# A change to a kernel

A Trainium2 kernel in raw Bass. Each change is traced through the code before it is run; then its result is given, and at the end why.

## The inputs

From the reference program:

~~~python
kernel_name = 'mk_gnn_resnorm_d4_gnn_r16_5ee241'
~~~

The reference program's inputs, by name, type and shape:

~~~text
x: float32 [6250, 16]
src: int32 [200000]
dst: int32 [200000]
edge_attr_16: float32 [200000, 16]
edge_attr_8: float32 [200000, 8]
edge_type_8: int32 [200000]
node_vec1: float32 [6250, 1]
L0_gnn_W_msg: float32 [16, 256]
L0_gnn_b_msg: float32 [256]
L0_gnn_W_attn: float32 [16, 256]
L0_gnn_b_attn: float32 [256]
L1_gnn_W1: float32 [8, 16, 16]
L1_gnn_root1: float32 [16, 16]
L1_gnn_b1: float32 [16]
L1_gnn_W2: float32 [8, 16, 16]
L1_gnn_root2: float32 [16, 16]
L1_gnn_b2: float32 [16]
L2_gnn_W_msg_tp: float32 [16, 8, 16]
L2_gnn_W_msg_lin: float32 [16, 16]
L2_gnn_W_upd_tp: float32 [16, 16, 16]
L2_gnn_W_upd_lin: float32 [16, 16]
L3_gnn_edge_w: float32 [3, 8, 256]
L3_gnn_edge_b: float32 [3, 256]
L3_gnn_root_w: float32 [3, 16, 16]
L3_gnn_root_b: float32 [3, 16]
L3_gnn_bn_gamma: float32 [2, 16]
L3_gnn_bn_beta: float32 [2, 16]
L3_gnn_pred_w: float32 [16, 16]
L3_gnn_pred_b: float32 [16]
~~~

## The kernel

This version passes the check below. Parts that the changes do not touch are left out, as marked.

~~~python
from contextlib import ExitStack
import concourse.bass as bass
from concourse import mybir
F32 = mybir.dt.float32
I32 = mybir.dt.int32
I16 = mybir.dt.int16
BF16 = mybir.dt.bfloat16
F32R = mybir.dt.float32r
ALU = mybir.AluOpType
ACT = mybir.ActivationFunctionType
X = mybir.AxisListType.X
N, D = 6250, 16
EDGES, E = 200000, 200704
NP, NJ, JT = 6272, 56, 49
CH, T = 128, 1568
C2 = D * D
U0 = 4
LASTS = 49
TB0, NB0 = 8, 196
TB, NB = 28, 56
BIG = 1e30
# ... lines 22 to 29 stand in the diff
class Signal:
    def __init__(self, sem):
        self.sem, self.given, self.taken = sem, 0, 0
    def up(self, n=1):
        self.given += n
        return self.sem, n
    def now(self):
        return self.sem, self.given
    def next(self, n=1):
        self.taken += n
        return self.sem, self.taken
class Since:
    def __init__(self, sem):
        self.sem, self.base = sem, 0
    def at(self, n):
        return self.sem, n + self.base
class Blk:
# ... lines 47 to 52 left out
    def exists(self):
        return not isinstance(self.i, int) or 0 <= self.u * self.i + self.k < self.n
    def on(self, d):
        return Blk(self.i, self.k + d, self.n, self.tb, self.u)
    def count(self, per, more):
        return self.i * (self.u * per) + (self.k * per + more)
    def slot(self, per, more):
        return self.i * per + more
    def cols(self):
        return bass.ds(self.i * (self.u * self.tb) + self.k * self.tb, self.tb)
def due(count):
    return not isinstance(count, int) or count > 0
def loop(eng, body, n, tb, first=None, last=None, u=2, tail=1):
    if first:
        first(Blk(0, 0, n, tb, u))
    for k in range(u):
        body(Blk(0, k, n, tb, u))
    with eng.Fori(1, n // u - tail) as i:
        for k in range(u):
            body(Blk(i, k, n, tb, u))
    for i in range(n // u - tail, n // u):
        for k in range(u):
            body(Blk(i, k, n, tb, u))
    if last:
        last(Blk(n // u - 1, u - 1, n, tb, u))
def bc(ap, n, at):
    x = ap.unsqueeze(at)
    shape = list(x.shape)
    shape[at] = n
    return x.to_broadcast(shape)
def flat(ap):
    return ap.rearrange("p j f -> p (j f)")
def program(nc, io, out):
    ctx = ExitStack()
    with ctx:
        def sem(name):
            return ctx.enter_context(nc.semaphore(name))
        def signal(name):
            return Signal(sem(name))
        def sb(name, shape, dt=F32, c=ctx):
            return c.enter_context(nc.sbuf_tensor(name, shape, dt))
        def dram(name, shape, dt=F32):
            return nc.dram_tensor(name, shape, dt, kind="Internal").ap()
        V, S, PE, PO, SP = nc.vector, nc.scalar, nc.tensor, nc.gpsimd, nc.sync
# ... lines 97 to 99 left out
        pick_a = dram("pick_a", (T, 128), I16)
        pick_b = dram("pick_b", (T, 128), I16)
# ... lines 102 to 107 left out
        keep = sb("keep", [CH, T + 1])
# ... lines 109 to 113 left out
        before = sb("chain_mask", [CH, CH])
# ... lines 115 to 129 left out
        PS = ctx.enter_context(nc.psum_tensor("PS", [128, 8, 512], F32))
        xT_ps = PS[:, 0:2, :].rearrange("p b c -> p (b c)")[:, 0:896]
        prod_ps = PS[:, 2:4, :].rearrange("p b c -> p (b c)")[:, 0:896]
        vd, pd = signal("vector_done"), signal("pool_done")
# ... lines 134 to 203 left out
        def setup_pool():
# ... lines 205 to 216 left out
            PO.affine_select(out=ident[:, :], in_=ident[:, :], compare_op=ALU.not_equal, fill=1.0,
                             base=0, pattern=[[-1, 128]], channel_multiplier=1).then_inc(*consts.up())
            PO.affine_select(out=down[0][:, :], in_=down[0][:, :], compare_op=ALU.not_equal, fill=1.0,
                             base=-1, pattern=[[1, 128]], channel_multiplier=-1).then_inc(*consts.up())
            PO.affine_select(out=down[1][:, :], in_=down[1][:, :], compare_op=ALU.not_equal, fill=1.0,
                             base=127, pattern=[[128, 128]], channel_multiplier=-1).then_inc(*consts.up())
            PO.affine_select(out=valid[:, :], in_=valid[:, :], compare_op=ALU.is_ge, fill=0.0,
                             base=N - 1, pattern=[[-128, NJ]], channel_multiplier=-1).then_inc(*consts.up())
            PO.affine_select(out=group_mask[:, :], in_=group_mask[:, :], compare_op=ALU.is_ge, fill=0.0,
                             base=0, pattern=[[-16, 8]], channel_multiplier=1).then_inc(*pd.up())
            PO.wait_ge(*pd.now())
            PO.affine_select(out=group_mask[:, :], in_=group_mask[:, :], compare_op=ALU.is_ge, fill=0.0,
                             base=15, pattern=[[16, 8]], channel_multiplier=-1).then_inc(*consts.up())
# ... lines 230 to 377 left out
        L = ExitStack()
        def pair(name):
            return [sem(f"{name}{k}") for k in TWO]
# ... lines 381 to 412 left out
        def l0_sync():
# ... lines 414 to 427 left out
            def store_sums(b):
# ... lines 429 to 436 left out
            def first(b):
# ... lines 438 to 440 left out
            def body(b):
# ... lines 442 to 463 left out
        def l0_tensor():
            def weigh(b, n, message):
# ... lines 466 to 469 left out
                for r in TWO:
                    row = 32 * (2 * (n % 2) + r)
                    mm = PE.matmul(PS[0:CH, 4 * message + 2 * (n % 2) + r, 0:C2], efT[b.k][row:row + D + 1, n // 2, :],
# ... lines 473 to 648 left out
        def chain_tensor():
            for k in TWO:
                for c in range(3):
                    of = last_s[:, c - 1, 128 * k:128 * k + 128] if c else last_m[:, 128 * k:128 * k + 128]
# ... lines 653 to 719 left out
        L = ExitStack()
        rb = [sb(f"rb{k}", [128, 7, 2 * C2], F32, L) for k in range(7)]
# ... lines 722 to 792 left out
        def times_tensor():
            PE.wait_ge(*bd_up.next())
            PE.wait_ge(*xT_up.next())
            for k in range(7):
                mm = PE.matmul(PS[:, 2 + k // 4, 128 * (k % 4):128 * (k % 4) + 128],
# ... lines 798 to 816 left out
        norm = sb("norm", [CH, T])
        L2 = ExitStack()
        L = ExitStack()
# ... lines 820 to 828 left out
        more = sb("more", [CH, 2, 8], F32, L)
# ... lines 830 to 845 left out
        def coef_pool():
            PO.wait_ge(*lg_clear.next(2))
            PO.affine_select(out=lt[:, :], in_=lt[:, :], compare_op=ALU.is_gt, fill=0.0,
                             base=0, pattern=[[1, CH]], channel_multiplier=-1).then_inc(*lg_up.up())
            PO.affine_select(out=gt[:, :], in_=gt[:, :], compare_op=ALU.is_gt, fill=0.0,
                             base=0, pattern=[[-1, CH]], channel_multiplier=1).then_inc(*lg_up.up())
# ... lines 852 to 860 left out
        def coef_vector():
            V.memset(lt[:, :], 1.0).then_inc(*lg_clear.up())
            V.memset(gt[:, :], 1.0).then_inc(*lg_clear.up())
            V.memset(norm[:, :], 0.0).then_inc(*vd.up())
            for k, of in enumerate((first_of, last_of)):
                V.tensor_scalar(dg[k][:, :], ident[0:CH, 0:CH], of[:, 0:1], None, ALU.mult).then_inc(*v2t.up())
            V.tensor_scalar(isf[:, :], dstf[:, :], first_of[:, 0:1], None, ALU.is_equal).then_inc(*vd.up())
            V.tensor_scalar(isl[:, :], dstf[:, :], last_of[:, 0:1], None, ALU.is_equal).then_inc(*vd.up())
# ... lines 869 to 879 left out
            for k, (row, of) in enumerate(((fr, last_of), (fr, first_of), (lr, last_of), (lr, first_of))):
                V.tensor_scalar(q_[k][:, :], row[:, :], of[:, 0:1], None, ALU.is_equal).then_inc(*vd.up())
# ... lines 882 to 886 left out
            for r in range(8):
                cr = coef_sb[:, :, r]
                V.wait_ge(*vd.now())
                V.tensor_scalar(cnt[:, :], ty[:, :], float(r), None, ALU.is_equal).then_inc(*vd.up())
                V.wait_ge(*vd.now())
                V.tensor_tensor_scan(cnt[:, :], keep[:, 0:T], cnt[:, :], 0.0, ALU.mult, ALU.add).then_inc(*vd.up())
# ... lines 893 to 899 left out
            V.nop().then_inc(*v2t.up())
            V.wait_ge(*t2v.next(2))
            V.tensor_copy(more[:, :, :], PS[0:CH, 2:4, 0:8]).then_inc(*vd.up())
            for r in range(8):
# ... lines 904 to 911 left out
                V.scalar_tensor_tensor(out=cnt[:, :], in0=ty[:, :], scalar=float(r), in1=cr,
                                       op0=ALU.is_equal, op1=ALU.mult).then_inc(*vd.up())
                V.wait_ge(*vd.now())
                V.tensor_tensor(norm[:, :], norm[:, :], cnt[:, :], ALU.add).then_inc(*vd.up())
            V.wait_ge(*vd.now())
            V.tensor_scalar(norm[:, :], norm[:, :], 1.0, None, ALU.max).then_inc(*vd.up())
            V.wait_ge(*vd.now())
            V.reciprocal(norm[:, :], norm[:, :]).then_inc(*vd.up())
            V.wait_ge(*vd.now())
            for r in range(8):
                V.scalar_tensor_tensor(out=coef_sb[:, :, r], in0=ty[:, :], scalar=float(r), in1=norm[:, :],
                                       op0=ALU.is_equal, op1=ALU.mult).then_inc(*co_up.up())
# ... lines 924 to 932 left out
        parts = sb("parts", [128, 2, KT, A9 * D], F32R)
        pick = sb("pick", [128, KT], F32)
        pick_row = sb("pick_row", [128, 1], F32)
# ... lines 936 to 941 left out
        iota_up, before_ps, patch_in, patch_up, patch_out = (signal("iota"), signal("sums_before"), signal("patches_got"),
                                                             signal("patches"), signal("patches_put"))
        def conv_constants_pool():
            PO.iota(pick[:, :], pattern=[[128, KT]], base=0, channel_multiplier=1,
                    allow_small_or_imprecise_dtypes=True).then_inc(*iota_up.up())
            PO.iota(gi[:, :], pattern=[[1, 8]], base=0, channel_multiplier=0,
                    allow_small_or_imprecise_dtypes=True).then_inc(*iota_up.up())
        def conv_constants_vector():
# ... lines 950 to 952 left out
            V.tensor_reduce(pick_row[:, :], gi[:, :], X, ALU.add).then_inc(*vd.up())
        conv_constants_pool()
        conv_constants_vector()
        def split_vector(x):
            big_ = tn[:, 0:JT, :].rearrange("p (a c) f -> p c a f", c=KT)
            src_ = x[:, 0:JT, :].rearrange("p (a c) f -> p c a f", c=KT)
# ... lines 959 to 965 left out
            for c in range(KT):
                V.tensor_copy(parts[:, 0, c, :].rearrange("p (a f) -> p a f", a=A9), big_[:, c, :, :]).then_inc(*vd.up())
                V.tensor_tensor(parts[:, 1, c, :].rearrange("p (a f) -> p a f", a=A9), src_[:, c, :, :],
                                big_[:, c, :, :], ALU.subtract).then_inc(*vd.up())
            V.wait_ge(*vd.now())
        def expand_sync(R, table, rows, weights, always):
# ... lines 972 to 975 left out
            for k in range(7):
                n = min(JT - 8 * k, 8)
                SP.wait_ge(*tab_up.next())
                SP.nop(nofuse=True)
# ... lines 980 to 982 left out
        def expand_vector(R, wide, rows):
            V.wait_ge(*every_up.next(16 * 8 * (R - 7)))
            for q in range(8):
                V.tensor_scalar(wide[:, q, :], every[:, 0:R, :].rearrange("p r o -> p (r o)"),
                                group_mask[:, q:q + 1], None, ALU.mult).then_inc(*wide_up.up())
            turn_vector()
            for k in range(7):
                at = 4 * (k % 2)
                V.wait_ge(*tab_ps.next())
                V.tensor_copy(rows[:, 8 * k:8 * k + 8, :].rearrange("p (q s) n -> p q (s n)", s=2),
                              PS[:, at:at + 4, 0:2 * R * D]).then_inc(*tab_up.up())
        def expand_tensor(R, x, wide):
# ... lines 995 to 997 left out
            for k in range(7):
# ... lines 999 to 1001 left out
                for q in range(4):
                    mm = PE.matmul(PS[:, at + q, 0:2 * R * D], xT[:, 128 * k:128 * k + 128],
                                   wide[:, 2 * q:2 * q + 2, :].rearrange("p s n -> p (s n)"))
                mm.then_inc(*tab_ps.up())
        def expand_nodes(name, x, weights, always=None, split=True):
            R = 9 if always is not None else 8
            table = table9 if always is not None else table8
            L = ExitStack()
            wide = sb(f"{name}wide", [128, 8, R * D], F32, L)
            rows = sb(f"{name}rows", [128, NJ, R * D], F32, L)
            expand_vector(R, wide, rows)
            expand_sync(R, table, rows, weights, always)
            expand_tensor(R, x, wide)
            if split:
                split_vector(x)
            nc.all_engine_barrier()
            L.close()
# ... lines 1019 to 1289 stand in the diff
                PO.wait_ge(*patch_up.next())
                PO.nop(nofuse=True)
                PO.indirect_dma_start(sums, bass.IndirectOffsetOnAxis(ap=patch_sum[:, 0:1], axis=0),
                                      patch_g[:, 0:D], None, bounds_check=lim_s, oob_is_err=False)\
                    .then_inc(*patch_out.up(16))
                PO.wait_ge(*patch_out.now())
                PO.nop(nofuse=True)
                for j in range(JT):
                    PO.indirect_dma_start(agg[:, j, :], None, sums,
                                          bass.IndirectOffsetOnAxis(ap=end_idx[:, j:j + 1], axis=0)).then_inc(s_agg, 16)
            def patch_vector():
                V.wait_ge(*patch_in.next(16))
                V.wait_ge(*before_ps.next())
                V.tensor_tensor(patch_g[:, 0:D], patch_g[:, 0:D], PS[0:CH, 0, 0:D], ALU.add).then_inc(*patch_up.up())
                V.wait_ge(*patch_up.now())
            patch_tensor()
            patch_pool()
# ... lines 1307 to 1309 left out
        def conv_by_source():
            L = ExitStack()
            G = TB // 4
            ix = [sb(f"mix{k}", [CH, TB], I32, L) for k in TWO]
            yg = [sb(f"myg{k}", [CH, TB, 8 * D], F32, L) for k in TWO]
            co = [sb(f"mco{k}", [CH, TB, 8], F32, L) for k in TWO]
            msg = [sb(f"mmsg{k}", [CH, TB, D], F32, L) for k in TWO]
# ... lines 1317 to 1321 left out
            hot = [sb(f"hot{k}", [CH, A7], BF16, L) for k in range(8)]
            io8 = sb("io8", [CH, 8], F32, L)
            mkb = sb("mkb", [CH, TB, 8], BF16, L)
            iob = sb("iob", [CH, A7], I16, L)
# ... lines 1326 to 1328 left out
            m_ix, m_g, m_co = pair("m_ix"), pair("m_g"), pair("m_co")
# ... lines 1330 to 1334 left out
            def first_pool():
                PO.iota(io8[:, :], pattern=[[1, 8]], base=0, channel_multiplier=0,
                        allow_small_or_imprecise_dtypes=True).then_inc(*m_iota.up())
                PO.iota(iob[:, :], pattern=[[1, A7]], base=0, channel_multiplier=0,
# ... lines 1339 to 1346 left out
            def m_sync():
                def load_ix(b):
                    if due(n := b.slot(16 * TB, 0)):
                        SP.wait_ge(m_g[b.k], n)
                        SP.nop(nofuse=True)
                    SP.dma_start(ix[b.k][:, :], dst_cols[:, b.cols()]).then_inc(m_ix[b.k], 16)
                    if due(n := b.on(-2).count(2, 1)):
                        SP.wait_ge(c_rd, n)
                        SP.nop(nofuse=True)
                    SP.dma_start(co[b.k][:, :, :], ea8_c[:, b.cols(), :]).then_inc(m_co[b.k], 16)
                def body(b):
                    if b.on(1).exists():
                        load_ix(b.on(1))
                loop(SP, body, NB, TB, first=load_ix)
            def m_pool():
                def gather(b):
                    PO.wait_ge(m_ix[b.k], b.slot(16, 16))
                    if due(n := b.on(-1).count(2, 0)):
                        PO.wait_ge(c_rd, n)
                    PO.nop(nofuse=True)
# ... lines 1367 to 1371 left out
            def m_tensor():
                def spread(b, q):
                    PE.wait_ge(c_lhs, b.count(3 * G, 3 * q + 3))
                    for r in range(4):
                        PE.wait_ge(c_hot, b.count(TB, 4 * q + r + 1))
                        for part in range(3):
                            for k in TWO:
                                mm = PE.matmul(PS[:, 6 + k, 0:A7 // 2], lhs[(G * b.k + q) % 2][:, r, part, :],
                                               hot[4 * ((G * b.k + q) % 2) + r][:, k * A7 // 2:(k + 1) * A7 // 2],
                                               start=False, stop=False)
                        mm.then_inc(c_ag, 1)
                def body(b):
# ... lines 1384 to 1393 left out
            def m_scalar():
                def body(b):
                    S.wait_ge(c_mk, b.count(1, 1))
                    if due(n := b.on(-1).count(3 * G, 0)):
                        S.wait_ge(c_lhs, n)
                    S.activation(mkx[b.k][:, :, :, :].rearrange("p t a f -> p (t a) f"),
                                 bc(mkb[:, :, :].rearrange("p t a -> p (t a)"), D, 2), ACT.Copy).then_inc(c_mkx, 1)
                    S.wait_ge(c_rd, b.count(2, 2))
                    if due(n := b.count(4, 0)):
                        S.wait_ge(c_ms, n)
                    S.activation(ms[:, :, :], msg[b.k][:, :, :], ACT.Silu, scale=(D * 8) ** -0.5).then_inc(c_ms, 1)
                    for n in range(3):
                        if n:
                            S.wait_ge(c_m3, b.count(2, n))
                        else:
                            S.wait_ge(c_ms, b.count(4, 1))
                        S.activation(m3[b.k][:, :, n, :], ms[:, :, :], ACT.Copy).then_inc(c_ms, 1)
                loop(S, body, NB, TB)
            def m_vector():
# ... lines 1413 to 1417 left out
                def scale_rows(b):
                    V.wait_ge(m_co[b.k], b.slot(16, 16))
                    V.wait_ge(m_g[b.k], b.slot(16 * TB, 16 * TB))
                    prods = yg[b.k][:, :, :].rearrange("p t (r o) -> p t r o", r=8)
                    V.tensor_tensor(prods, prods, bc(co[b.k][:, :, :], D, 3), ALU.mult).then_inc(c_rd, 1)
                def add_up(b):
                    V.wait_ge(c_rd, b.count(2, 1))
                    if due(n := b.on(-1).count(4, 0)):
                        V.wait_ge(c_ms, n)
                    V.tensor_reduce(msg[b.k][:, :, :], yg[b.k][:, :, :].rearrange("p t (r o) -> p t o r", r=8),
                                    X, ALU.add).then_inc(c_rd, 1)
# ... lines 1429 to 1431 left out
                def scatter_operands(b, q):
# ... lines 1433 to 1438 left out
                    for n in range(3):
                        V.tensor_tensor(lhs[(G * b.k + q) % 2][:, :, n, :].rearrange("p t (a f) -> p t a f", a=8),
                                        mkx[b.k][:, 4 * q:4 * q + 4, :, :],
                                        bc(m3[b.k][:, 4 * q:4 * q + 4, n, :], 8, 2), ALU.mult).then_inc(c_lhs, 1)
                    for r in range(4):
                        if due(m := b.count(TB, 4 * q + r - 7)):
                            V.wait_ge(c_ag, m)
                        V.tensor_scalar(hot[4 * ((G * b.k + q) % 2) + r][:, :], iob[:, :], bst[:, 4 * q + r:4 * q + r + 1], None,
                                        ALU.is_equal).then_inc(c_hot, 1)
                def body(b):
# ... lines 1449 to 1589 left out
        def update_tensor():
            PE.wait_ge(*wu_in.next(16))
            for j in range(0, NJ, 2):
                PE.wait_ge(*v2t.next())
                for k in range(4):
                    mm = PE.transpose(PS[:, 0, 128 * k:128 * k + 128], zu[:, 128 * k:128 * k + 128], ident[:, :])
                mm.then_inc(*t2v.up())
                PE.wait_ge(*v2t.next())
                for k in range(4):
                    mm = PE.matmul(PS[:, 4 + k // 2, (j // 2) * D:(j // 2) * D + D], zuT[:, k, :], wu[:, k % 2, :],
# ... lines 1600 to 1707 left out
def kernel(**inputs):
# ... lines 1709 to 1714 left out
    for name in NAMES:
# ... lines 1716 to 1719 left out
        if name == "edge_attr_16":
            turned = np.zeros((T // 4, 4, 32, CH), arr.dtype)
# ... lines 1722 to 1735 left out
~~~

## The check

Each version is built for the chip and then run in the instruction-level simulator with its race detector on. The run must end, and the outputs must be finite and agree with the reference within bounds. A version can fail by a data race, a semaphore race, a deadlock, NaN or inf, wrong values, a read of memory that it has not written, or a refusal by the build. The simulator fills memory that was never written with NaN and refuses most reads of bytes that still belong to an earlier tile. The race detector takes semaphore waits and drains, with what follows from them, as order. Queue order serves between TensorE's matmuls and transposes, except in the row-tile case below; on another engine it does not order a compute instruction's write after an earlier compute instruction's read, whatever the distance. It also counts as data races, when nothing orders them, two engines on one PSUM bank and 32-partition quadrant, reads included; two matmuls from different row tiles of one tiling mode into one bank and quadrant; and two Pool instructions in which different Q7 cores both read or both write the same 16 partitions, the cores being counted from each operand's start partition. A wait on an engine's compute instruction covers its earlier compute instructions. Most reads of SBUF or PSUM bytes last written under another tensor's name are refused, padding included.

## Change 1, to the kernel above

~~~diff
--- before.py
+++ after.py
@@ -22,8 +22,8 @@
 SKIP = 1 << 20
 A7 = 784
 TBC, NBC = 56, 28
-NG, HG = 36, 5
-HALF = ((0, 3), (3, 5))
+NG, HG = 24, 8
+NPK = TBC - NG
 A9, KT = 7, 7
 EPS = 1e-5
 TWO = range(2)
@@ -1019,271 +1019,362 @@
         c_ix, c_co, c_st = pair("c_ix"), pair("c_co"), pair("c_st")
         h_ra, h_rb = pair("h_ra"), pair("h_rb")
         c_ix, c_co, c_st, h_ra, h_rb = ([Since(x) for x in two_] for two_ in (c_ix, c_co, c_st, h_ra, h_rb))
-        c_sc, c_tr, c_msg, c_run = Since(sem("c_sc")), Since(sem("c_tr")), Since(sem("c_msg")), Since(sem("c_run"))
-        h_oh, h_g, h_mk = Since(sem("h_oh")), Since(sem("h_pg")), Since(sem("h_mk"))
-        h_sel, h_cp = Since(sem("h_sel")), Since(sem("h_cp"))
+        c_sc, c_pr, c_al, c_tr, c_msg = (Since(sem(n)) for n in ("c_sc", "c_pr", "c_al", "c_tr", "c_msg"))
+        c_kp, c_cr, c_run, c_tp = (Since(sem(n)) for n in ("c_kp", "c_cr", "c_run", "c_tp"))
+        h_oh, h_cv, h_g, h_mk, h_sel = (Since(sem(n)) for n in ("h_oh", "h_cv", "h_pg", "h_mk", "h_sel"))
+        c_gs = [[Since(x) for x in pair(n)] for n in ("c_typed_rows", "c_rows")]
         LOOP = dict(n=NBC, tb=TBC)
-        def par(b, q):
-            return (HG * b.k + q) % 2
         def conv(no, name, edge, both=False):
             L = ExitStack()
             R = 9 if both else 8
             Y0 = 0 if both else NG
-            MS, TR = (1, 3) if both else (2, 2)
+            NSC, NTR = (6, 13) if both else (0, 6)
             index_c = src_c if both else typed
             table = table9 if both else table8.rearrange("n (r o) -> (n r) o", o=D)
             ix = [sb(f"{name}ix{k}", [CH, NG], I32, L) for k in TWO]
             co = [sb(f"{name}co{k}", [CH, TBC - Y0, 8], F32, L) for k in TWO]
             yr = None if both else [sb(f"{name}yr{k}", [CH, NG, D], F32, L) for k in TWO]
             yg = [sb(f"{name}yg{k}", [CH, TBC - Y0, R * D], F32, L) for k in TWO]
-            msg = [sb(f"{name}msg{k}", [CH, TBC, D], F32, L) for k in TWO]
-            run = [sb(f"{name}run{k}", [CH, TBC, D], F32, L) for k in TWO]
-            WD = [512 * (z - a) for a, z in HALF]
-            hot_ = [sb(f"{name}hot{k}", [128, KT, WD[k]], F32R, L) for k in TWO]
-            ra = [sb(f"{name}ra{k}", [128, WD[k]], I16, L) for k in TWO]
-            rb2 = [sb(f"{name}rb{k}", [128, WD[k]], I16, L) for k in TWO]
+            run = [sb(f"{name}run{k}", [CH, D, TBC], F32, L) for k in TWO]
+            turned = [sb(f"{name}turned{k}", [CH, TBC, D], F32, L) for k in TWO]
+            kp = [sb(f"{name}kp{k}", [CH, D, TBC], F32, L) for k in TWO]
+            hb = [sb(f"{name}hb{k}", [128, KT, 1024], BF16, L) for k in TWO]
+            hot_ = [sb(f"{name}hot{k}", [128, KT, 512], F32R, L) for k in TWO]
+            ra = [sb(f"{name}ra{k}", [128, 2048], I16, L) for k in TWO]
+            rb2 = [sb(f"{name}rb{k}", [128, 2048], I16, L) for k in TWO]
             mx = [dstf[0:A9 * D, 512 * k:512 * k + 512] for k in TWO]
-            c_g = pair(f"{name}_g")
+            c_g = c_gs[both]
             sums_c = sums[0:E, :].rearrange("(p t) f -> p t f", p=CH)
             def groups(b, more):
                 return b.count(HG, more)
             def some(b, first, n):
                 return bass.ds(b.i * (2 * TBC) + b.k * TBC + first, n)
+            def weighed(q):
+                bank = (6, 0)[q % 2]
+                return PS[:, bank:bank + 2, :].rearrange("p g (t c) -> p (g t) c", c=256)
             def conv_sync():
-                def load_ix(b):
-                    if due(n := b.slot(16 * NG, 0)):
-                        SP.wait_ge(c_g[b.k], n)
-                        SP.nop(nofuse=True)
-                    SP.dma_start(ix[b.k][:, :], index_c[:, some(b, 0, NG)]).then_inc(c_ix[b.k].sem, 16)
-                def load_co(b):
-                    if due(n := b.on(-2).count(1, 1)):
-                        SP.wait_ge(*c_sc.at(n))
-                        SP.nop(nofuse=True)
-                    SP.dma_start(co[b.k][:, :, :], edge[:, some(b, Y0, TBC - Y0), :]).then_inc(c_co[b.k].sem, 16)
                 def rows(b, half, from_):
-                    return from_[some(b, NG + 4 * HALF[half][0], 4 * (HALF[half][1] - HALF[half][0])), :]\
-                        .rearrange("(a t) c -> a (t c)", a=1).to_broadcast([128, WD[half]])
+                    return from_[some(b, NG + 16 * half, 16), :].rearrange("(a t) c -> a (t c)", a=1).to_broadcast([128, 2048])
                 def load_low(b, half):
-                    if due(n := b.on(-1).count(2 * KT, KT + KT * half)):
+                    if due(n := b.on(-1).count(4 * KT, 2 * KT * half + 2 * KT)):
                         SP.wait_ge(*h_oh.at(n))
                         SP.nop(nofuse=True)
                     SP.dma_start(rb2[half][:, :], rows(b, half, pick_b)).then_inc(h_rb[half].sem, 16)
                 def load_high(b, half):
-                    if due(n := groups(b.on(-1), HALF[half][1])):
+                    if due(n := groups(b.on(-1), 4 * half + 4)):
                         SP.wait_ge(*h_mk.at(n))
                         SP.nop(nofuse=True)
                     SP.dma_start(ra[half][:, :], rows(b, half, pick_a)).then_inc(h_ra[half].sem, 16)
+                def load_ix(b):
+                    if due(n := b.slot(16 * NG, 0)):
+                        SP.wait_ge(*c_g[b.k].at(n))
+                        SP.nop(nofuse=True)
+                    SP.dma_start(ix[b.k][:, :], index_c[:, some(b, 0, NG)]).then_inc(c_ix[b.k].sem, 16)
+                def load_co(b):
+                    if due(n := groups(b.on(-2), HG)):
+                        SP.wait_ge(*c_pr.at(n))
+                        SP.nop(nofuse=True)
+                        if both:
+                            SP.wait_ge(*c_sc.at(b.on(-2).count(NSC, NSC)))
+                            SP.nop(nofuse=True)
+                    SP.dma_start(co[b.k][:, :, :], edge[:, some(b, Y0, TBC - Y0), :]).then_inc(c_co[b.k].sem, 16)
                 def store_sums(b):
-                    SP.wait_ge(*c_run.at(b.count(D, D)))
+                    SP.wait_ge(*c_tp.at(b.count(1, 1)))
                     SP.nop(nofuse=True)
-                    SP.dma_start(sums_c[:, b.cols(), :], run[b.k][:, :, :]).then_inc(c_st[b.k].sem, 16)
-                def picks_ahead(nx):
-                    if nx.on(1).exists():
-                        load_low(nx.on(1), 1)
-                def picks_after(nx):
-                    if nx.on(1).exists():
-                        load_high(nx.on(1), 0)
-                    if nx.on(2).exists():
-                        load_low(nx.on(2), 0)
-                    if nx.on(1).exists():
-                        load_high(nx.on(1), 1)
+                    SP.dma_start(sums_c[:, b.cols(), :], turned[b.k][:, :, :]).then_inc(c_st[b.k].sem, 16)
                 def first(b):
-                    load_low(b, 0)
-                    load_low(b, 1)
-                    load_high(b, 0)
-                    load_high(b, 1)
-                    load_ix(b)
-                    load_ix(b.on(1))
-                    load_co(b)
-                    load_co(b.on(1))
-                    load_low(b.on(1), 0)
-                    picks_ahead(b)
-                    picks_after(b)
+                    for half in TWO:
+                        load_low(b, half)
+                        load_high(b, half)
+                    for k in TWO:
+                        load_ix(b.on(k))
+                        load_co(b.on(k))
+                    for half in TWO:
+                        load_low(b.on(1), half)
+                        load_high(b.on(1), half)
                 def body(b):
-                    if b.on(2).exists():
+                    more = b.on(2).exists()
+                    if more:
                         load_ix(b.on(2))
+                        load_low(b.on(2), 0)
                     if b.on(-1).exists():
                         store_sums(b.on(-1))
-                    if b.on(1).exists():
-                        picks_ahead(b.on(1))
-                    if b.on(2).exists():
+                    if more:
                         load_co(b.on(2))
-                    if b.on(1).exists():
-                        picks_after(b.on(1))
-                loop(SP, body, **LOOP, first=first, last=store_sums, tail=2)
+                        load_high(b.on(2), 0)
+                        load_low(b.on(2), 1)
+                        load_high(b.on(2), 1)
+                loop(SP, body, **LOOP, first=first, last=store_sums)
                 for k in TWO:
                     SP.wait_ge(*c_st[k].at(16 * NBC // 2))
             def conv_pool():
                 def gather(b):
                     PO.wait_ge(*c_ix[b.k].at(b.slot(16, 16)))
                     PO.nop(nofuse=True)
-                    if due(n := b.on(-2).count(MS, MS)):
+                    if due(n := b.on(-2).count(2, 2)):
                         PO.wait_ge(*c_msg.at(n))
                         PO.nop(nofuse=True)
                     for q in range(NG):
                         to = yg[b.k][:, q, :] if both else yr[b.k][:, q, :]
                         PO.indirect_dma_start(to, None, table, bass.IndirectOffsetOnAxis(ap=ix[b.k][:, q:q + 1], axis=0))\
-                            .then_inc(c_g[b.k], 16)
+                            .then_inc(c_g[b.k].sem, 16)
                 loop(PO, gather, **LOOP)
             def conv_tensor():
-                def pick_rows(b, n):
-                    q, third = n // 3, n % 3
-                    half = int(q >= HALF[1][0])
-                    if third == 0:
-                        PE.wait_ge(*h_oh.at(b.count(2 * KT, KT + KT * half)))
+                def pick_rows(b, q, m0, m1):
+                    if m0 == 0:
+                        PE.wait_ge(*h_cv.at(groups(b, q + 1)))
                         if due(m := groups(b, q - 1)):
                             PE.wait_ge(*h_mk.at(m))
-                    at = 512 * (q - HALF[half][0])
-                    for m in range((14 * third + 2) // 3, (14 * third + 16) // 3):
-                        mm = PE.matmul(PS[0:A9 * D, 4 + par(b, q), :], parts[:, m % 2, m // 2, :],
-                                       hot_[half][:, m // 2, at:at + 512], start=(m == 0), stop=(m == 2 * KT - 1))
-                    if third == 2:
+                    for m in range(m0, m1):
+                        mm = PE.matmul(PS[0:A9 * D, 4 + q % 2, :], parts[:, m % 2, m // 2, :],
+                                       hot_[q % 2][:, m // 2, :], start=(m == 0), stop=(m == 2 * KT - 1))
+                    if m1 == 2 * KT:
                         mm.then_inc(h_g.sem, 1)
                 def weigh_rows(b, q):
                     PE.wait_ge(*h_mk.at(groups(b, q + 1)))
                     if due(n := groups(b, q - 1)):
-                        PE.wait_ge(*h_cp.at(n))
+                        PE.wait_ge(*c_pr.at(n))
+                        if both:
+                            PE.wait_ge(*c_al.at(n))
                     for r in range(4):
-                        mm = PE.matmul(PS[:, (6, 0)[par(b, q)] + r // 2, R * D * (r % 2):R * D * (r % 2) + R * D],
-                                       mx[par(b, q)][:, 128 * r:128 * r + 128],
+                        mm = PE.matmul(weighed(q)[:, r, 0:R * D], mx[q % 2][:, 128 * r:128 * r + 128],
                                        every[0:A9 * D, 0:R, :].rearrange("p r o -> p (r o)"))
                     mm.then_inc(h_sel.sem, 1)
+                def steps(nx, b):
+                    for q in range(HG):
+                        if nx:
+                            pick_rows(nx, q, 0, 9)
+                        if q:
+                            if nx:
+                                weigh_rows(nx, q - 1)
+                        elif b:
+                            weigh_rows(b, HG - 1)
+                        if nx:
+                            pick_rows(nx, q, 9, 2 * KT)
                 def first(b):
-                    for q in range(HG):
-                        for n in range(3):
-                            pick_rows(b, 3 * q + n)
-                            if q and n == 0:
-                                weigh_rows(b, q - 1)
+                    steps(b, None)
                 def body(b):
-                    nx = b.on(1) if b.on(1).exists() else None
-                    if nx:
-                        pick_rows(nx, 0)
-                    weigh_rows(b, HG - 1)
-                    if nx:
-                        for n in range(1, 3 * HG):
-                            pick_rows(nx, n)
-                            if n > 1 and n % 3 == 0:
-                                weigh_rows(nx, n // 3 - 1)
+                    steps(b.on(1) if b.on(1).exists() else None, b)
                 loop(PE, body, **LOOP, first=first)
             def conv_scalar():
-                def copy_rows(b, q):
-                    S.wait_ge(*h_sel.at(groups(b, q + 1)))
-                    if due(n := b.on(-2).count(MS, MS)):
-                        S.wait_ge(*c_msg.at(n))
-                    at, bank = NG - Y0 + 4 * q, (6, 0)[par(b, q)]
-                    S.activation(yg[b.k][:, at:at + 4, :].rearrange("p (g t) n -> p g (t n)", g=2),
-                                 PS[0:CH, bank:bank + 2, 0:2 * R * D], ACT.Copy).then_inc(h_cp.sem, 1)
+                def widen(b, q):
+                    S.wait_ge(*h_oh.at(b.count(4 * KT, KT * (q // 2) + KT)))
+                    if due(n := groups(b, q - 1)):
+                        S.wait_ge(*h_g.at(n))
+                    at = 512 * (q % 2)
+                    S.activation(hot_[q % 2][:, :, :], hb[q // 2 % 2][:, :, at:at + 512], ACT.Copy).then_inc(h_cv.sem, 1)
+                def copy_always(b, q):
+                    if both:
+                        S.wait_ge(*h_sel.at(groups(b, q + 1)))
+                        if due(n := b.on(-2).count(2, 2)):
+                            S.wait_ge(*c_msg.at(n))
+                        S.activation(yg[b.k][:, NG + 4 * q:NG + 4 * q + 4, 8 * D:], weighed(q)[:, :, 8 * D:9 * D], ACT.Copy)\
+                            .then_inc(c_al.sem, 1)
+                def keeps(b):
+                    if due(n := b.on(-2).count(1, 1)):
+                        S.wait_ge(*c_run.at(n))
+                    S.activation(kp[b.k][:, :, 1:], bc(keep[:, some(b, 1, TBC - 1)], D, 1), ACT.Copy).then_inc(c_kp.sem, 1)
+                def turn(b):
+                    S.wait_ge(*c_run.at(b.count(1, 1)))
+                    if due(n := b.slot(16, 0)):
+                        S.wait_ge(*c_st[b.k].at(n))
+                    S.activation(turned[b.k][:, :, :], run[b.k][:, :, :].rearrange("p f t -> p t f"), ACT.Copy)\
+                        .then_inc(c_tp.sem, 1)
+                def steps(nx, b):
+                    for p in range(HG):
+                        if p < HG - 1:
+                            if nx:
+                                widen(nx, p + 1)
+                        elif nx and nx.on(1).exists():
+                            widen(nx.on(1), 0)
+                        if p == 0 and b:
+                            copy_always(b, HG - 1)
+                        if p == 1 and b and b.on(-1).exists():
+                            turn(b.on(-1))
+                        if p == 2 and b:
+                            keeps(b)
+                        if p and nx:
+                            copy_always(nx, p - 1)
                 def first(b):
-                    for q in range(HG - 1):
-                        copy_rows(b, q)
+                    widen(b, 0)
+                    steps(b, None)
                 def body(b):
-                    copy_rows(b, HG - 1)
-                    if b.on(1).exists():
-                        for q in range(HG - 1):
-                            copy_rows(b.on(1), q)
-                loop(S, body, **LOOP, first=first)
+                    steps(b.on(1) if b.on(1).exists() else None, b)
+                loop(S, body, **LOOP, first=first, last=turn)
             def conv_vector():
-                def one_hot(b, half):
-                    V.wait_ge(*h_rb[half].at(b.count(16, 16)))
-                    if due(n := groups(b.on(-1), HALF[half][1])):
-                        V.wait_ge(*h_g.at(n))
-                    for c in range(KT):
-                        V.tensor_scalar(hot_[half][:, c, :], rb2[half][:, :], pick[:, c:c + 1], None, ALU.is_equal)\
-                            .then_inc(h_oh.sem, 1)
+                def one_hot(b, j, c):
+                    if j > 3:
+                        b, j = b.on(1), j - 4
+                    if not b.exists():
+                        return
+                    if c == 0:
+                        if j % 2 == 0:
+                            V.wait_ge(*h_rb[j // 2].at(b.count(16, 16)))
+                        if due(n := groups(b, 2 * j - 2)):
+                            V.wait_ge(*h_cv.at(n))
+                    V.tensor_scalar(hb[j % 2][:, c, :], rb2[j // 2][:, 1024 * (j % 2):1024 * (j % 2) + 1024], pick[:, c:c + 1], None,
+                                    ALU.is_equal).then_inc(h_oh.sem, 1)
+                def one_hots(nx, p, n):
+                    if nx and n < 3 + p % 2:
+                        one_hot(nx, (p + 3) // 2 if p % 2 else (p + 2) // 2, n if p % 2 else 4 + n)
                 def mask(b, q):
-                    half = int(q >= HALF[1][0])
-                    if q == HALF[half][0]:
-                        V.wait_ge(*h_ra[half].at(b.count(16, 16)))
+                    if q % 4 == 0:
+                        V.wait_ge(*h_ra[q // 4].at(b.count(16, 16)))
                     V.wait_ge(*h_g.at(groups(b, q + 1)))
                     if due(n := groups(b, q - 1)):
                         V.wait_ge(*h_sel.at(n))
-                    at = 512 * (q - HALF[half][0])
-                    V.scalar_tensor_tensor(out=mx[par(b, q)][:, :], in0=ra[half][0:A9 * D, at:at + 512],
-                                           scalar=pick_row[0:A9 * D, 0:1], in1=PS[0:A9 * D, 4 + par(b, q), :],
+                    V.scalar_tensor_tensor(out=mx[q % 2][:, :], in0=ra[q // 4][0:A9 * D, 512 * (q % 4):512 * (q % 4) + 512],
+                                           scalar=pick_row[0:A9 * D, 0:1], in1=PS[0:A9 * D, 4 + q % 2, :],
                                            op0=ALU.is_equal, op1=ALU.mult).then_inc(h_mk.sem, 1)
-                def scale_rows(b):
-                    V.wait_ge(*c_co[b.k].at(b.slot(16, 16)))
-                    V.wait_ge(*h_cp.at(groups(b, HG)))
-                    if both:
-                        V.wait_ge(c_g[b.k], b.slot(16 * NG, 16 * NG))
-                    prods = yg[b.k][:, :, 0:8 * D].rearrange("p t (r o) -> p t r o", r=8)
-                    V.tensor_tensor(prods, prods, bc(co[b.k][:, :, :], D, 3), ALU.mult).then_inc(c_sc.sem, 1)
-                def add_halves(b):
+                def scale_picked(b, q):
+                    V.wait_ge(*h_sel.at(groups(b, q + 1)))
+                    if q == 0:
+                        V.wait_ge(*c_co[b.k].at(b.slot(16, 16)))
+                        if due(n := b.on(-2).count(2, 2)):
+                            V.wait_ge(*c_msg.at(n))
+                    ts = slice(NG - Y0 + 4 * q, NG - Y0 + 4 * q + 4)
+                    V.tensor_tensor(yg[b.k][:, ts, 0:8 * D].rearrange("p t (r o) -> p t r o", r=8),
+                                    weighed(q)[:, :, 0:8 * D].rearrange("p t (r o) -> p t r o", r=8),
+                                    bc(co[b.k][:, ts, :], D, 3), ALU.mult).then_inc(c_pr.sem, 1)
+                def scale_gathered(b, n):
+                    ts = slice(4 * n, 4 * n + 4)
+                    V.wait_ge(*c_g[b.k].at(b.slot(16 * NG, 64 * n + 64)))
+                    if n == 0:
+                        V.wait_ge(*c_co[b.k].at(b.slot(16, 16)))
+                    prods = yg[b.k][:, ts, 0:8 * D].rearrange("p t (r o) -> p t r o", r=8)
+                    V.tensor_tensor(prods, prods, bc(co[b.k][:, ts, :], D, 3), ALU.mult).then_inc(c_sc.sem, 1)
+                def halve(b, ts, width):
                     y = yg[b.k]
-                    V.wait_ge(*c_sc.at(b.count(1, 1)))
-                    V.tensor_tensor(y[:, :, 0:4 * D], y[:, :, 0:4 * D], y[:, :, 4 * D:8 * D], ALU.add).then_inc(c_tr.sem, 1)
-                def add_up(b):
+                    V.tensor_tensor(y[:, ts, 0:width], y[:, ts, 0:width], y[:, ts, width:2 * width], ALU.add)\
+                        .then_inc(c_tr.sem, 1)
+                def by_feature(b, ts):
+                    return run[b.k][:, :, ts].rearrange("p f t -> p t f")
+                def run_free(b):
+                    if due(n := b.on(-2).count(1, 1)):
+                        V.wait_ge(*c_tp.at(n))
+                    if due(n := b.on(-1).count(1, 1)):
+                        V.wait_ge(*c_cr.at(n))
+                def add_both(b, k):
                     y = yg[b.k]
-                    V.wait_ge(*c_tr.at(b.count(TR, 1)))
-                    V.tensor_tensor(y[:, :, 0:2 * D], y[:, :, 0:2 * D], y[:, :, 2 * D:4 * D], ALU.add).then_inc(c_tr.sem, 1)
-                    if due(n := b.on(-1).count(D, 0)):
+                    if k < 6:
+                        scale_gathered(b, k)
+                    elif k < 13:
+                        n = k - 6
+                        if n < 3:
+                            V.wait_ge(*c_sc.at(b.count(NSC, 2 * n + 2)))
+                        else:
+                            V.wait_ge(*c_pr.at(groups(b, 2 * n - 4)))
+                        halve(b, slice(8 * n, 8 * n + 8), 4 * D)
+                    elif k < 17:
+                        n = k - 13
+                        V.wait_ge(*c_tr.at(b.count(NTR, (14 * n + 21) // 8)))
+                        halve(b, slice(14 * n, 14 * n + 14), 2 * D)
+                    elif k < 19:
+                        n = k - 17
+                        V.wait_ge(*c_tr.at(b.count(NTR, 9 + 2 * n)))
+                        halve(b, slice(28 * n, 28 * n + 28), D)
+                    elif k < 21:
+                        n = k - 19
+                        V.wait_ge(*c_tr.at(b.count(NTR, 12 + n)))
+                        if n == 0:
+                            run_free(b)
+                        else:
+                            V.wait_ge(*c_al.at(groups(b, HG)))
+                        ts = slice(28 * n, 28 * n + 28)
+                        V.tensor_tensor(by_feature(b, ts), y[:, ts, 0:D], y[:, ts, 8 * D:], ALU.add).then_inc(c_msg.sem, 1)
+                    elif k == 21:
+                        carry_in(b)
+                    elif k == 22:
+                        by_destination(b)
+                def add_typed(b, k):
+                    y = yg[b.k]
+                    if k == 0:
+                        V.wait_ge(*c_g[b.k].at(b.slot(16 * NG, 16 * NG)))
+                        run_free(b)
+                        V.tensor_tensor(by_feature(b, slice(0, NG)), yr[b.k][:, :, :], bc(norm[:, some(b, 0, NG)], D, 2),
+                                        ALU.mult).then_inc(c_msg.sem, 1)
+                    elif k < 5:
+                        V.wait_ge(*c_pr.at(groups(b, 2 * k)))
+                        halve(b, slice(8 * k - 8, 8 * k), 4 * D)
+                    elif k < 7:
+                        n = k - 5
+                        V.wait_ge(*c_tr.at(b.count(NTR, 2 + 2 * n)))
+                        halve(b, slice(16 * n, 16 * n + 16), 2 * D)
+                    elif k == 7:
+                        V.wait_ge(*c_tr.at(b.count(NTR, 6)))
+                        V.tensor_tensor(by_feature(b, slice(NG, TBC)), y[:, :, 0:D], y[:, :, D:2 * D], ALU.add)\
+                            .then_inc(c_msg.sem, 1)
+                    elif k == 8:
+                        carry_in(b)
+                    elif k == 9:
+                        by_destination(b)
+                def carry_in(b):
+                    V.wait_ge(*c_msg.at(b.count(2, 2)))
+                    if due(n := b.count(1, 0)):
                         V.wait_ge(*c_run.at(n))
-                    if both:
-                        V.wait_ge(*c_tr.at(b.count(TR, 2)))
-                        V.tensor_tensor(y[:, :, 0:D], y[:, :, 0:D], y[:, :, D:2 * D], ALU.add).then_inc(c_tr.sem, 1)
-                        V.wait_ge(*c_tr.at(b.count(TR, 3)))
-                        V.tensor_tensor(msg[b.k][:, :, :], y[:, :, 0:D], y[:, :, 8 * D:], ALU.add).then_inc(c_msg.sem, 1)
-                    else:
-                        V.wait_ge(c_g[b.k], b.slot(16 * NG, 16 * NG))
-                        V.tensor_tensor(msg[b.k][:, 0:NG, :], yr[b.k][:, :, :], bc(norm[:, some(b, 0, NG)], D, 2), ALU.mult)\
-                            .then_inc(c_msg.sem, 1)
-                        V.wait_ge(*c_tr.at(b.count(TR, 2)))
-                        V.tensor_tensor(msg[b.k][:, NG:, :], y[:, :, 0:D], y[:, :, D:2 * D], ALU.add).then_inc(c_msg.sem, 1)
+                    V.scalar_tensor_tensor(out=run[b.k][:, :, 0], in0=run[1 - b.k][:, :, TBC - 1], scalar=keep[:, some(b, 0, 1)],
+                                           in1=run[b.k][:, :, 0], op0=ALU.mult, op1=ALU.add).then_inc(c_cr.sem, 1)
                 def by_destination(b):
-                    V.wait_ge(*c_msg.at(b.count(MS, MS)))
-                    if due(n := b.count(D, 0)):
-                        V.wait_ge(*c_run.at(n))
-                    if due(n := b.slot(16, 0)):
-                        V.wait_ge(*c_st[b.k].at(n))
-                    for f in range(D):
-                        V.tensor_tensor_scan(run[b.k][:, :, f], keep[:, b.cols()], msg[b.k][:, :, f],
-                                             run[1 - b.k][:, TBC - 1, f:f + 1], ALU.mult, ALU.add).then_inc(c_run.sem, 1)
+                    V.wait_ge(*c_cr.at(b.count(1, 1)))
+                    V.wait_ge(*c_kp.at(b.count(1, 1)))
+                    sums_ = run[b.k][:, :, :].rearrange("p f t -> p (f t)")
+                    V.tensor_tensor_scan(sums_, kp[b.k][:, :, :].rearrange("p f t -> p (f t)"), sums_, 0.0, ALU.mult, ALU.add)\
+                        .then_inc(c_run.sem, 1)
+                def steps(nx, b):
+                    for p in range(HG):
+                        one_hots(nx, p, 0)
+                        if b:
+                            if both:
+                                add_both(b, 3 * p)
+                            else:
+                                add_typed(b, p)
+                        one_hots(nx, p, 1)
+                        if b and both:
+                            add_both(b, 3 * p + 1)
+                        one_hots(nx, p, 2)
+                        if nx:
+                            mask(nx, p)
+                        if b and both:
+                            add_both(b, 3 * p + 2)
+                        one_hots(nx, p, 3)
+                        if p == 0:
+                            if b:
+                                scale_picked(b, HG - 1)
+                        elif nx:
+                            scale_picked(nx, p - 1)
+                    if b and not both:
+                        add_typed(b, 8)
+                        add_typed(b, 9)
                 def first(b):
-                    one_hot(b, 0)
-                    one_hot(b, 1)
-                    for q in range(HG):
-                        mask(b, q)
-                        if q == 2:
-                            one_hot(b.on(1), 0)
+                    for c in range(KT):
+                        one_hot(b, 0, c)
+                    for c in range(4):
+                        one_hot(b, 1, c)
+                    steps(b, None)
                 def body(b):
-                    nx = b.on(1) if b.on(1).exists() else None
-                    if b.on(-1).exists():
-                        by_destination(b.on(-1))
-                    if nx:
-                        mask(nx, 0)
-                        one_hot(nx, 1)
-                    scale_rows(b)
-                    if nx:
-                        mask(nx, 1)
-                    add_halves(b)
-                    if nx:
-                        mask(nx, 2)
-                    if b.on(2).exists():
-                        one_hot(b.on(2), 0)
-                    add_up(b)
-                    if nx:
-                        mask(nx, 3)
-                        mask(nx, 4)
-                loop(V, body, **LOOP, first=first, last=by_destination)
+                    steps(b.on(1) if b.on(1).exists() else None, b)
+                loop(V, body, **LOOP, first=first)
             for k in TWO:
                 V.memset(run[k][:, :, :], 0.0).then_inc(*vd.up())
+                V.memset(kp[k][:, :, 0:1], 0.0).then_inc(*vd.up())
             V.wait_ge(*vd.now())
             conv_sync()
             conv_pool()
             conv_tensor()
             conv_scalar()
             conv_vector()
-            for of, per in ((c_ix, 16), (c_co, 16), (c_st, 16)):
-                for k in TWO:
-                    of[k].base += per * NBC // 2
+            for of in c_ix + c_co + c_st:
+                of.base += 16 * NBC // 2
             for of in h_ra + h_rb:
                 of.base += 16 * NBC
-            for of, per in ((c_sc, 1), (c_tr, TR), (c_msg, MS), (c_run, D), (h_oh, 2 * KT), (h_g, HG), (h_mk, HG),
-                            (h_sel, HG), (h_cp, HG)):
+            for of in c_g:
+                of.base += 16 * NG * NBC // 2
+            for of, per in ((c_sc, NSC), (c_pr, HG), (c_al, HG * both), (c_tr, NTR), (c_msg, 2), (c_kp, 1), (c_cr, 1), (c_run, 1),
+                            (c_tp, 1), (h_oh, 4 * KT), (h_cv, HG), (h_g, HG), (h_mk, HG), (h_sel, HG)):
                 of.base += per * NBC
             nc.all_engine_barrier()
             def patch_tensor():
-                PE.matmul(PS[0:CH, 0, 0:D], before[:, :], run[1][:, TBC - 1, :]).then_inc(*before_ps.up())
+                PE.matmul(PS[0:CH, 0, 0:D], before[:, :], run[1][:, :, TBC - 1]).then_inc(*before_ps.up())
             def patch_pool():
                 PO.indirect_dma_start(patch_g[:, 0:D], None, sums,
                                       bass.IndirectOffsetOnAxis(ap=patch_sum_src[:, 0:1], axis=0)).then_inc(*patch_in.up(16))
~~~

### Trace

1. The hunks, in order.
   - Constants: `NG, HG = 24, 8`, so 24 gathered and 32 picked columns per 56-column block. `HALF` goes and `NPK` comes.
   - Semaphores: `h_cp` goes. `c_pr`, `c_al`, `c_kp`, `c_cr`, `c_tp`, `h_cv` and shared `c_gs` come.
   - Buffers: `msg` goes. `turned`, `kp` and `hb` (BF16) come; `run` becomes `[CH, D, TBC]`; `hot_` is 512 wide; `ra`/`rb2` are 2048 wide.
   - Sync: loads are per half of 16 columns; `store_sums` stores `turned`.
   - Tensor: `pick_rows` uses banks 4/5; `weigh_rows` uses banks 6–7 or 0–1 at 256-column pitch.
   - Scalar: `widen`, `copy_always`, `keeps` and `turn` replace `copy_rows`.
   - Vector: `scale_picked` reads PSUM directly; the halving is spread out; one flat scan replaces 16.
   - Bases and `patch_tensor` follow the new layout.

2. Space, `both` form, bytes per partition. Old: 288 + 3584 + 64512 + 14336 (`msg`, `run`) + 71680 (`hot_`) + 10240 = 164640. New: 192 + 3584 + 64512 + 21504 (`run`, `turned`, `kp`) + 28672 (`hb`) + 28672 (`hot_`) + 16384 = 163520. It shrinks. The other form has a 32768-byte `yg`, far below. No space fault.

3. Shapes. `from_[some(b, NG + 16 * half, 16), :]` gives 16·128 = 2048 int16 values; half 1 ends at 24+32 = 56. `weighed(q)` is `[128, 4, 256]`, and the weighed row is 144 or 128 columns, so two fit per bank. `keeps` writes 16×55. The scan covers 896 elements. All agree.

4. Operands. `scale_picked` has one PSUM input (`weighed(q)`) and one SBUF input (`co`); the Trainium skill's PSUM page allows VectorE one PSUM tensor input. `hb` holds 0/1 in BF16, exactly representable, and `widen` writes F32R by ScalarE. Nothing illegal is printed.

5. First reads of new memory. Does carry-in of block 0 read unwritten bytes? It reads `run[1][:, :, TBC - 1]`, and `V.memset(run[k][:, :, :], 0.0)` with `V.wait_ge(*vd.now())` precedes it. Column 0 of `kp` is set by memset, columns 1–55 by `keeps`, and the scan waits on `c_kp`. A zero in column 0 separates the 16 features. Closed.

6. One-hot pipeline. `first` makes j=0 with c 0..6 and j=1 with c 0..3. Step p=0 adds j=1, c 4..6; p=1 gives j=2, c 0..3; p=5 and p=6 make j=4, the next block's j=0; p=7 starts its j=1. Thus 28 increments come per block, matching `4 * KT`. At S step p=7 `widen(nx.on(1), 0)` needs the next block's first seven, issued by V at p=5 and 6. No cycle here. The `hb[0]` overwrite at j=2 waits for `h_cv` 2, the widens of q=0 and 1. Closed.

7. Tensor cycle. At q, PE runs pick(q) part one, weigh(q-1), then the rest of pick(q). For q=3: pick waits `h_cv` 4 and `h_mk` 2; weigh(2) waits `h_mk` 3 and `c_pr` 1. V at p=3 runs mask(3) after pick(3), then scale(2). At p=2, V already did mask(2) and scale(1). Each dependency points backward. At the block edge weigh(b,7) waits `c_pr` 6, given during the preceding steps. No deadlock shows.

8. Counts. `both`: 6 gathered scalings = NSC; 7+4+2 halvings = 13 = NTR. Otherwise 4+2 = 6 = NTR. `c_msg` gets 2 either way. Widening halving n=3 waits `c_pr` 2, n=6 waits 8. For `both`, k=15 (n=2) waits `c_tr` (28+21)//8 = 6, covering columns to 48, enough for 28..42. Closed.

9. Output and turning. The flat scan increments `c_run`; `turn` waits on it, and the store waits on `c_tp`. Before rewriting `turned[k]`, `turn` waits for the previous store; before rewriting `run[k]`, `run_free` waits for its turn and for the next block's carry. Closed.

10. PSUM under two readers. With `both`, ScalarE runs `S.wait_ge(*h_sel.at(groups(b, q + 1)))` and reads `weighed(q)[:, :, 8 * D:9 * D]`. VectorE runs `V.wait_ge(*h_sel.at(groups(b, q + 1)))` and reads `weighed(q)[:, :, 0:8 * D]`. Both views lie in the same two banks: 6–7 for even q, 0–1 for odd q, on all 128 partitions. Columns differ, but the Trainium skill's PSUM page makes a collision a matter of bank and quadrant, reads against reads and disjoint columns included.

11. Is one read ordered after the other by some other path? Take block 0, q=0.
    - V to S: S issues `copy_always(nx, 0)` at p=1, after `widen(nx, 2)`. That widen waits `h_oh` 14 (finished in V's step p=0) and `h_g` 1. V's `scale_picked(nx, 0)` stands at the end of its p=1, later than that 14th one-hot. S therefore does not wait for it. The `c_msg` wait in `copy_always` concerns block b-2 and is not due here.
    - S to V: before `scale_picked(nx, 0)`, V waits `h_cv` 2 (widens 0 and 1) through `one_hot(nx, 2, 0)`, and `h_g` 2 in mask(1). Pick of q=1 needs `h_cv` 2 only. S's copy stands after the third widen, so it is not covered.
    - `weigh_rows` waits on both `c_pr` and `c_al`; that orders the next write to the bank, not the two readers.
   The two reads are unordered. The same pattern holds for a middle q=3: S's copy follows widen(5), and V's scale at p=4 has waited at most for widens through pick(4).

12. Was this present before? In the removed code ScalarE alone read banks 6–7 and 0–1 in `copy_rows`, while VectorE read banks 4–5 in `mask`. The pair is new. In the `both=False` form `copy_always` does nothing, so only VectorE reads. The calls of `conv` are left out, but the `both` arm and `table9` plainly serve a conv that is run.

13. Remaining place: `patch_tensor` reads `run[1][:, :, TBC - 1]` after the barrier; block 27 uses k=1, so it is the last total. Fine.

14. Weighing: space, shapes, counts and cycles close. The one fault is two engines reading one PSUM bank and quadrant with no order, met in the first group of block 0 of the conv with `both`, on every schedule as far as ordering goes. The forecast is a data race on banks 6–7 between `copy_always` and `scale_picked`.

Verdict before the run: it fails with a data race (chance of passing: 5 in 100).

### Result

The version failed with a data race.

~~~text
PsumBankConflict: PSUM bank conflict (core 0): DVE READ(PS) and the earlier Activation READ(PS) both use PSUM bank 6, partitions 0-31, and nothing orders them: the earlier instruction is Activation instruction #1247 and engine DVE is only synchronized with Activation instructions through #1245.
Prior Instruction I-15814 : ACT Activation wait:S[h_sel]>=449 out=[dt.float32@c0yg0_set+3584:[[8064, 128], [144, 4], [1, 16]]] in=[dt.float32@PS_set+3200:[[4096, 128], [256, 4], [1, 16]], 0, 1, 0] func=ActivationFunctionType.Copy  update:S[c_al]++1
Current Instruction I-16244 : DVE TensorTensor wait:S[c_co0]>=464 out=[dt.float32@c0yg0_set+3456:[[8064, 128], [144, 4], [1, 128]]] in=[dt.float32@PS_set+3072:[[4096, 128], [256, 4], [1, 128]], dt.float32@c0co0_set+192:[[448, 128], [1, 32], [0, 16]]] op=AluOpType.mult  update:S[c_pr]++1
~~~

## Trying a fix

Steps 10 and 11 found it: Activation #1247 is `copy_always`, DVE's read is `scale_picked`, both bank 6; DVE knows Activation only through #1245. Scalar must wait on `c_pr`. Separately, `64 * n + 64` counts unordered gathers sharing one semaphore; only the full count proves rows landed.

~~~diff
--- before.py
+++ after.py
@@ -1167,4 +1167,5 @@
                     if both:
                         S.wait_ge(*h_sel.at(groups(b, q + 1)))
+                        S.wait_ge(*c_pr.at(groups(b, q + 1)))
                         if due(n := b.on(-2).count(2, 2)):
                             S.wait_ge(*c_msg.at(n))
@@ -1239,5 +1240,5 @@
                 def scale_gathered(b, n):
                     ts = slice(4 * n, 4 * n + 4)
-                    V.wait_ge(*c_g[b.k].at(b.slot(16 * NG, 64 * n + 64)))
+                    V.wait_ge(*c_g[b.k].at(b.slot(16 * NG, 16 * NG)))
                     if n == 0:
                         V.wait_ge(*c_co[b.k].at(b.slot(16, 16)))
~~~

Each `copy_always` now follows `scale_picked` of its group, and `weigh_rows` already waits for both before rewriting the bank. The widen that Vector's step p needs precedes Scalar's copy of group p - 1, also at the block edge, so no cycle appears. Full gather counts remove a second hazard and depend only on older blocks. No count or space total changes. The `both` loop body is still unrun, so some other hidden fault is the main risk. Chance of passing: 83 in 100.

The patched version passed the check.

The pass confirms that both patched waits together satisfy the check; it does not prove the gather hunk alone, and the patched version was not run on a chip. The patch cures both faults. The check asks only for an order between the two reads; Scalar's wait on `c_pr` is one way to give it. The patch gives up the overlap of `copy_always` with `scale_picked` of one group, and of `scale_gathered` with the block's gathers in flight. The `h_sel` wait left in `copy_always` is implied by the new `c_pr` wait.

## Why change 1 failed

By the check's rule, two engines' reads of one PSUM bank and quadrant need an order. Before the change, `scale_rows` read `yg` in SBUF after `h_cp`, and waited for all `16 * NG` of `c_g`. That full count matters because writes of different gathers are unordered. A chip is harmed whenever the two reads overlap in time: the Trainium skill's PSUM page measures ScalarE-read against VectorE-read, disjoint columns included, as `PSUM_COLLISION` with wrong data.

The trace in hindsight. The forecast of a data race was right. Steps 10 and 11 decided it, by finding both reads behind the same `h_sel` count with no wait between them, and the copy behind a third `widen`.

Step 14 is false in "The one fault". `scale_gathered` waits for `64 * n + 64` on `c_g`, which 24 in-flight gathers of 16 each share. The Trainium skill's DMA page says early completions of later DMAs can fill such a count, so n = 0 may pass before its four gathers land. The failing run names only the bank conflict, and no run kept the partial count with that conflict mended, so how the check would name this fault is not known.

The space, one-hot and halving counts of steps 2, 6 and 8 recompute correctly. Step 12 rested on left-out calls of `conv`; the name `c0yg0` with 144-wide rows settles that the `both` form runs.

To carry over. When a change lets a second engine read a PSUM bank and quadrant directly, check that semaphore waits, direct or through other engines, order one read after the other, since a wait by the next writer on both orders nothing between them. When gathers in flight share one semaphore, check that no wait trusts a partial count.
